# A change to a kernel

A Trainium2 kernel in Tile for eight cores. Each change is traced through the code before it is run; then its result is given, and at the end why.

## The inputs

From the reference program:

~~~python
kernel_name = 'mk_conv_seq_d1_conv_nchw384_r4_a9dfc2'
~~~

The reference program's inputs, by name, type and shape, before any split over the cores:

~~~text
x: bfloat16 [32, 96, 56, 56]
L0_conv_g1: bfloat16 [96]
L0_conv_b1: bfloat16 [96]
L0_conv_w_qkv: bfloat16 [96, 288]
L0_conv_b_qkv: bfloat16 [288]
L0_conv_w_proj: bfloat16 [96, 96]
L0_conv_b_proj: bfloat16 [96]
L0_conv_g2: bfloat16 [96]
L0_conv_b2: bfloat16 [96]
L0_conv_w_fc1: bfloat16 [96, 192]
L0_conv_b_fc1: bfloat16 [192]
L0_conv_w_fc2: bfloat16 [192, 96]
L0_conv_b_fc2: bfloat16 [96]
~~~

## The kernel

This version passes the check below.

~~~python
import numpy as np
import concourse.bass as bass
import concourse.tile as tile
from concourse import mybir
from concourse.libnrt import (
    PhysicalAddress,
    get_dma_mask_from_physical,
    logical_to_physical_core_id,
)
BF = mybir.dt.bfloat16
F32 = mybir.dt.float32
I32 = mybir.dt.int32
ACT = mybir.ActivationFunctionType
ALU = mybir.AluOpType
N_IMG = 4
C = 96
T = 3136
HP = 1792
BT = 392
PRE = "L0_conv_"
def input_shard_spec():
    return {"x": (("core_a", "core_b", "hbm"), None, None, None)}
def _constants():
    eye = np.eye(128, dtype=np.float32)
    center = np.eye(96, dtype=np.float32) - 1.0 / 96.0
    onehot = np.zeros((96, 7), np.float32)
    onehot[:, 3] = 1.0
    hmask = np.zeros((96, 4), np.float32)
    for p in range(96):
        hmask[p, (p // 8) % 4] = 1.0
    mj = np.zeros((96, 3, 64), np.float32)
    mi = np.zeros((96, 3, 4, 49), np.float32)
    reg = np.zeros((3, 49), np.int64)
    for r in range(7):
        for c in range(7):
            reg[0, r * 7 + c] = int(c >= 4)
            reg[1, r * 7 + c] = int(r >= 4)
            reg[2, r * 7 + c] = 2 * int(r >= 4) + int(c >= 4)
    for g in range(3):
        for t in range(3):
            for k in range(4):
                ind = (reg[t] == k).astype(np.float32)
                if not ind.any():
                    continue
                mj[32 * g + k, t, :49] = -100.0 * (1.0 - ind)
                mi[32 * g + k, t, :, :] = ind[None, :]
    return eye, center, onehot, hmask, mj.reshape(96, -1), mi.reshape(96, -1)
def kernel(tc, ins, outs):
    nc = tc.nc
    x_in = ins["x"]
    out = outs[0]
    P = lambda k: ins[PRE + k]
    stage = nc.dram_tensor("stage_in", [7, N_IMG, 2, C, T // 2], BF)
    from contextlib import ExitStack
    with ExitStack() as es:
        es.enter_context(nc.allow_low_precision(reason="bf16 activations"))
        const = es.enter_context(tc.tile_pool(name="const", bufs=1))
        sb = es.enter_context(tc.tile_pool(name="sb", bufs=2))
        dr = es.enter_context(tc.tile_pool(name="dr", bufs=2, space=bass.MemoryType.DRAM))
        psS = es.enter_context(tc.tile_pool(name="psS", bufs=2, space=bass.MemoryType.PSUM))
        psM = es.enter_context(tc.tile_pool(name="psM", bufs=4, space=bass.MemoryType.PSUM))
        def mm_psum(parts=128, cols=512, dt=F32):
            return psM.tile([parts, cols], dt, name="mm", tag="mm")
        xn = []
        for n in range(N_IMG):
            t = sb.tile([C, 56, 56], BF, name="xn")
            nc.sync.dma_start(out=t[:, 0:53, :], in_=x_in[n, :, 3:56, :])
            nc.sync.dma_start(out=t[:, 53:56, :], in_=x_in[n, :, 0:3, :])
            xn.append(t)
        eye, center, onehot, hmask, mj, mi = _constants()
        def const_load(name, arr, dt):
            src = nc.inline_tensor(arr, name=name + "_src")
            t = const.tile(list(arr.shape), dt, name=name)
            nc.gpsimd.dma_start(t[:], src[:])
            return t
        identb = const_load("identb", eye, BF)
        centf = const_load("centf", center, F32)
        oneh = const_load("oneh", onehot, BF)
        hm = const_load("hm", hmask, F32)
        mjt = const_load("mjt", mj, BF)
        mit = const_load("mit", mi, BF)
        def col_load(key, lo, hi):
            t16 = const.tile([hi - lo, 1], BF, name=f"{key}{lo}_h")
            nc.scalar.dma_start(out=t16[:], in_=P(key)[lo:hi].rearrange("(c o) -> c o", o=1))
            t = const.tile([hi - lo, 1], F32, name=f"{key}{lo}_f")
            nc.vector.tensor_copy(out=t[:], in_=t16[:])
            return t16, t
        wqkv_b = const.tile([C, 288], BF, name="wqkv_b")
        nc.scalar.dma_start(out=wqkv_b[:], in_=P("w_qkv")[:, :])
        wp = const.tile([C, C], BF, name="wp")
        nc.scalar.dma_start(out=wp[:], in_=P("w_proj")[:, :])
        w1_b = const.tile([C, 192], BF, name="w1_b")
        nc.scalar.dma_start(out=w1_b[:], in_=P("w_fc1")[:, :])
        w2a = const.tile([128, C], BF, name="w2a")
        nc.scalar.dma_start(out=w2a[:], in_=P("w_fc2")[0:128, :])
        w2b = const.tile([128, 2, C], BF, name="w2b")
        nc.vector.memset(w2b[:], 0.0)
        nc.scalar.dma_start(out=w2b[0:64, 0, :], in_=P("w_fc2")[128:192, :])
        nc.scalar.dma_start(out=w2b[64:128, 1, :], in_=P("w_fc2")[128:192, :])
        g1h, g1 = col_load("g1", 0, 96)
        b1h, b1 = col_load("b1", 0, 96)
        g2h, g2 = col_load("g2", 0, 96)
        b2h, b2 = col_load("b2", 0, 96)
        _, bq = col_load("b_qkv", 0, 96)
        _, bk = col_load("b_qkv", 96, 192)
        _, bv = col_load("b_qkv", 192, 288)
        _, bp = col_load("b_proj", 0, 96)
        _, bf1a = col_load("b_fc1", 0, 128)
        bf1b16 = const.tile([128, 1], BF, name="bf1b16")
        for h in range(2):
            nc.scalar.dma_start(out=bf1b16[64 * h:64 * h + 64, :],
                                in_=P("b_fc1")[128:192].rearrange("(c o) -> c o", o=1))
        _, bf2 = col_load("b_fc2", 0, 96)
        epsc = const.tile([128, 1], F32, name="epsc")
        nc.vector.memset(epsc[:], 1e-5)
        wgf = const.tile([C, 288], F32, name="wgf")
        nc.vector.tensor_scalar(out=wgf[:], in0=wqkv_b[:], scalar1=g1[:], scalar2=None, op0=ALU.mult)
        ps = mm_psum()
        nc.tensor.matmul(ps[0:96, 0:288], lhsT=centf[:], rhs=wgf[:], start=True, stop=True)
        wq = const.tile([C, 96], BF, name="wq")
        nc.vector.tensor_scalar(out=wq[:], in0=ps[0:96, 0:96], scalar1=8 ** -0.5, scalar2=None, op0=ALU.mult)
        wkv = const.tile([C, 192], BF, name="wkv")
        nc.vector.tensor_copy(out=wkv[:], in_=ps[0:96, 96:288])
        w1f = const.tile([C, 192], F32, name="w1f")
        nc.vector.tensor_scalar(out=w1f[:], in0=w1_b[:], scalar1=g2[:], scalar2=None, op0=ALU.mult)
        ps = mm_psum()
        nc.tensor.matmul(ps[0:96, 0:192], lhsT=centf[:], rhs=w1f[:], start=True, stop=True)
        w1 = const.tile([C, 192], BF, name="w1")
        nc.vector.tensor_copy(out=w1[:], in_=ps[0:96, 0:192])
        ps = mm_psum()
        for i in range(3):
            nc.tensor.matmul(ps[0:96, 2 * i:2 * i + 1], lhsT=wqkv_b[:, 96 * i:96 * i + 96], rhs=b1h[:],
                             start=True, stop=True)
        nc.tensor.matmul(ps[0:128, 8:9], lhsT=w1_b[:, 0:128], rhs=b2h[:], start=True, stop=True)
        nc.tensor.matmul(ps[0:64, 10:11], lhsT=w1_b[:, 128:192], rhs=b2h[:], start=True, stop=True)
        nc.tensor.matmul(ps[64:128, 10:11], lhsT=w1_b[:, 128:192], rhs=b2h[:], start=True, stop=True)
        qb = const.tile([C, 1], F32, name="qb")
        nc.vector.tensor_scalar(out=qb[:], in0=ps[0:96, 0:1], scalar1=bq[:], scalar2=8 ** -0.5,
                                op0=ALU.add, op1=ALU.mult)
        kb = const.tile([C, 1], F32, name="kb")
        nc.vector.tensor_scalar(out=kb[:], in0=ps[0:96, 2:3], scalar1=bk[:], scalar2=None, op0=ALU.add)
        vb = const.tile([C, 1], F32, name="vb")
        nc.vector.tensor_scalar(out=vb[:], in0=ps[0:96, 4:5], scalar1=bv[:], scalar2=None, op0=ALU.add)
        fb1a = const.tile([128, 1], F32, name="fb1a")
        nc.vector.tensor_scalar(out=fb1a[:], in0=ps[:, 8:9], scalar1=bf1a[:], scalar2=None, op0=ALU.add)
        fb1b = const.tile([128, 1], F32, name="fb1b")
        nc.vector.tensor_tensor(out=fb1b[:], in0=ps[:, 10:11], in1=bf1b16[:], op=ALU.add)
        wpf = const.tile([C, C], F32, name="wpf")
        nc.vector.tensor_copy(out=wpf[:], in_=wp[:])
        ps = mm_psum()
        nc.tensor.matmul(ps[0:96, 0:1], lhsT=wpf[:], rhs=vb[:], start=True, stop=True)
        pb = const.tile([C, 1], F32, name="pb")
        nc.vector.tensor_scalar(out=pb[:], in0=ps[0:96, 0:1], scalar1=bp[:], scalar2=None, op0=ALU.add)
        NB = 3
        kpads, vbds, pts = [], [], []
        for i in range(NB):
            t = const.tile([C, 8, 64], BF, name=f"kpad{i}")
            nc.gpsimd.memset(t[:], 0.0)
            kpads.append(t)
            t = const.tile([128, 4, 2, 12, 9], BF, name=f"vbd{i}")
            nc.gpsimd.memset(t[:], 0.0)
            nc.gpsimd.memset(t[0:49, :, 0, :, 8:9], 1.0)
            nc.gpsimd.memset(t[64:113, :, 1, :, 8:9], 1.0)
            vbds.append(t)
        NPT = 6
        for i in range(NPT):
            t = const.tile([128, 4 * 196 + 16], BF, name=f"pt{i}")
            nc.gpsimd.memset(t[:, 784:800], 1.0)
            pts.append(t)
        xss = []
        for i in range(2):
            t = const.tile([C, T + 16], BF, name=f"xs{i}")
            nc.gpsimd.memset(t[:, T:T + 16], 0.0)
            xss.append(t)
        def padded(name, num):
            ts = []
            for i in range(num):
                t = const.tile([C, 2, HP], BF, name=f"{name}{i}")
                nc.gpsimd.memset(t[:, :, 1568:HP], 0.0)
                ts.append(t)
            return ts
        xwp = padded("xw", 3)
        fp = padded("f", 2)
        xs2s = [const.tile([C, T], BF, name=f"xs2_{i}") for i in range(2)]
        qbds = []
        for i in range(2):
            t = const.tile([C, 4, T], BF, name=f"qbd{i}")
            (nc.vector if i == 0 else nc.gpsimd).memset(t[:], 0.0)
            qbds.append(t)
        ones = const.tile([C, 1], BF, name="ones")
        nc.vector.memset(ones[:], 1.0)
        def layernorm(src, dst, halves):
            nh = len(halves)
            nc_ = 14 * nh
            h0 = halves[0]
            x2 = sb.tile([C, nh, HP], BF, name=f"x2{nh}", bufs=3 - nh)
            for k in range(nh):
                nc.vector.tensor_tensor(out=x2[:, k], in0=src[:, h0 + k], in1=src[:, h0 + k], op=ALU.mult)
                yield
            st = mm_psum()
            for part, sv in enumerate((src[:, h0:h0 + nh], x2[:])):
                for k in range(nh):
                    v = sv[:, k].rearrange("p (a c) -> p c a", c=14)
                    for c in range(14):
                        col = part * nc_ + k * 14 + c
                        nc.tensor.matmul(st[:, col:col + 1], lhsT=v[:, c, :], rhs=ones[:], start=True, stop=True)
            ms = sb.tile([128, 56], F32, name="ms")
            nc.vector.tensor_scalar(out=ms[:, 0:2 * nc_], in0=st[:, 0:2 * nc_], scalar1=1.0 / 96, scalar2=None,
                                    op0=ALU.mult)
            yield
            var = sb.tile([128, 28], F32, name="var")[:, 0:nc_]
            sq = sb.tile([128, 28], F32, name="sq")[:, 0:nc_]
            y = sb.tile([128, 28], F32, name="y")[:, 0:nc_]
            r = sb.tile([128, 28], BF, name="rr")[:, 0:nc_]
            nc.vector.tensor_tensor(out=sq, in0=ms[:, 0:nc_], in1=ms[:, 0:nc_], op=ALU.mult)
            nc.vector.tensor_tensor(out=var, in0=ms[:, nc_:2 * nc_], in1=sq, op=ALU.subtract)
            nc.vector.tensor_scalar(out=var, in0=var, scalar1=0.0, scalar2=1e-5, op0=ALU.max, op1=ALU.add)
            nc.vector.tensor_scalar(out=y.bitcast(I32), in0=var.bitcast(I32), scalar1=1, scalar2=None,
                                    op0=ALU.logical_shift_right)
            nc.vector.tensor_scalar(out=y.bitcast(I32), in0=y.bitcast(I32), scalar1=-1.0,
                                    scalar2=float(0x5F3759DF), op0=ALU.mult, op1=ALU.add)
            for it in range(3):
                nc.vector.tensor_tensor(out=sq, in0=y, in1=y, op=ALU.mult)
                nc.vector.scalar_tensor_tensor(out=sq, in0=sq, scalar=-0.5, in1=var, op0=ALU.mult, op1=ALU.mult)
                nc.vector.scalar_tensor_tensor(out=r if it == 2 else y, in0=sq, scalar=1.5, in1=y,
                                               op0=ALU.add, op1=ALU.mult)
            rd = dr.tile([nh, 112, 14], BF, name=f"rd{nh}")
            nc.sync.dma_start(out=rd[:].rearrange("h p c -> p h c"),
                              in_=r[0:112].rearrange("p (h c) -> p h c", h=nh))
            rb = sb.tile([C, nh, 1568], BF, name=f"rb{nh}", bufs=3 - nh)
            nc.sync.dma_start(out=rb[:], in_=rd[:].rearrange("h p c -> (h p c)").partition_broadcast(C))
            yield
            yield
            for k in range(nh):
                q = slice((h0 + k) * 1568, (h0 + k) * 1568 + 1568)
                nc.vector.tensor_tensor(out=dst[:, q], in0=src[:, h0 + k, 0:1568], in1=rb[:, k], op=ALU.mult)
                yield
        def permute(n):
            xw = xwp[n % 3]
            ds = [xw[:, h, 0:1568].rearrange("p (wr wc r c) -> p wr wc r c", wr=4, wc=8, r=7) for h in range(2)]
            s = xn[n][:].rearrange("p (wr r) c -> p wr r c", r=7)
            for wr in range(8):
                o_ = ds[wr // 4][:, wr % 4, 0:7].rearrange("p w r c -> p r w c")
                i_ = s[:, wr, :, 3:52].rearrange("p r (w c) -> p r w c", c=7)
                if n == 0 and wr % 2:
                    nc.vector.tensor_copy(out=o_, in_=i_)
                else:
                    nc.gpsimd.tensor_copy(out=o_, in_=i_)
                if wr % 2:
                    yield
            for h in range(2):
                nc.gpsimd.tensor_copy(out=ds[h][:, :, 7, :, 0:4], in_=s[:, 4 * h:4 * h + 4, :, 52:56])
                nc.gpsimd.tensor_copy(out=ds[h][:, :, 7, :, 4:7], in_=s[:, 4 * h:4 * h + 4, :, 0:3])
            yield
        cnt = {"b": 0, "pt": 0}
        def qproj(n, xs):
            qt = sb.tile([C, T], BF, name="qt", bufs=1)
            for b in range(8):
                ps = mm_psum()
                nc.tensor.matmul(ps[0:96, 0:BT], lhsT=wq[:], rhs=xs[:, b * BT:b * BT + BT], start=True, stop=True)
                nc.scalar.activation(out=qt[:, b * BT:(b + 1) * BT], in_=ps[0:96, 0:BT], func=ACT.Identity,
                                     bias=qb[:])
                if b % 4 == 3:
                    hs = slice((b - 3) * BT, (b + 1) * BT)
                    for r in range(4):
                        for g in range(3):
                            rows = slice(32 * g + 8 * r, 32 * g + 8 * r + 8)
                            nc.sync.dma_start(out=qbds[n % 2][rows, r, hs], in_=qt[rows, hs])
                yield
        WINS = [[(dp * 4 + y), (dp * 4 + 2 + y)] for dp in range(2) for y in range(2)]
        kps, vs, ops, ons, ots, ptg = {}, {}, {}, {}, {}, {}
        def kv(i):
            n, wr = divmod(i, 8)
            xs, t0 = xss[n % 2], wr * BT
            kp, vbd = kpads[i % NB], vbds[i % NB]
            ps = mm_psum()
            nc.tensor.matmul(ps[0:96, 0:BT], lhsT=wkv[:, 0:96], rhs=xs[:, t0:t0 + BT], start=True, stop=True)
            nc.vector.tensor_copy(out=kp[:, :, 0:49], in_=ps[0:96, 0:BT].rearrange("p (w j) -> p w j", j=49))
            ps = mm_psum()
            for pr in range(4):
                for w in range(2):
                    win = WINS[pr][w]
                    nc.tensor.matmul(ps[64 * w:64 * w + 64, 96 * pr:96 * pr + 96],
                                     lhsT=xs[:, t0 + win * 49:t0 + win * 49 + 64], rhs=wkv[:, 96:192],
                                     start=True, stop=True)
            for w in range(2):
                s = slice(64 * w, 64 * w + 49)
                (nc.vector.tensor_copy if w else nc.scalar.copy)(
                    out=vbd[s, :, w, :, 0:8], in_=ps[s, 0:384].rearrange("p (a h d) -> p a h d", a=4, h=12))
        def scores(i, g):
            n, wr = divmod(i, 8)
            qbd, t0, kp = qbds[n % 2], wr * BT, kpads[i % NB]
            S = psS.tile([128, 2, 512], F32, name="S")
            gs = slice(32 * g, 32 * g + 32)
            for pr in range(4):
                for w in range(2):
                    win = WINS[pr][w]
                    o = S[64 * w:64 * w + 64, pr // 2, (pr % 2) * 196:(pr % 2) * 196 + 196]
                    mt = (1 if wr == 7 else -1) if win < 7 else (2 if wr == 7 else 0)
                    nc.tensor.matmul(o, lhsT=kp[gs, win, :], rhs=qbd[gs, :, t0 + win * 49:t0 + win * 49 + 49],
                                     start=True, stop=(mt < 0))
                    if mt >= 0:
                        nc.tensor.matmul(o, lhsT=mjt[gs, mt * 64:mt * 64 + 64],
                                         rhs=mit[gs, mt * 196:mt * 196 + 196], start=False, stop=True)
            pt = pts[(3 * i + g) % NPT]
            nc.scalar.activation(out=pt[:, 0:784].rearrange("p (a c) -> p a c", a=2), in_=S[:, :, 0:392],
                                 func=ACT.Exp)
            ptg[i, g] = pt
        def pv(i, g):
            if g == 0:
                ops[i] = mm_psum()
            ov = ops[i][:, 0:432].rearrange("p (a w h e) -> p a w h e", a=2, w=2, h=12)
            for dp in range(2):
                for h in range(4 * g, 4 * g + 4):
                    for y in range(2):
                        pr = dp * 2 + y
                        c0 = pr * 196 + (h % 4) * 49
                        nc.tensor.matmul(ov[64 * y:64 * y + 64, dp, :, h, :], lhsT=ptg[i, g][:, c0:c0 + 64],
                                         rhs=vbds[i % NB][:, pr, :, h, :], start=True, stop=True)
        def norm(i):
            o2 = ops.pop(i)[:, 0:432].rearrange("p (b e) -> p b e", e=9)
            rs = sb.tile([128, 48], F32, name="rs", bufs=3)
            nc.vector.reciprocal(out=rs[:].rearrange("p (b o) -> p b o", o=1), in_=o2[:, :, 8:9])
            on = sb.tile([128, 4, 96], BF, name="on", bufs=3)
            nc.vector.tensor_tensor(out=on[:].rearrange("p a (h d) -> p (a h) d", d=8), in0=o2[:, :, 0:8],
                                    in1=rs[:].rearrange("p (b o) -> p b o", o=1).to_broadcast([128, 48, 8]),
                                    op=ALU.mult)
            ons[i] = on
        def transp(i):
            pt_ = mm_psum(128, 512, BF)
            on = ons.pop(i)
            for a in range(4):
                nc.tensor.transpose(pt_[0:96, 128 * a:128 * a + 128], on[:, a, :], identb[:])
            ot = sb.tile([C, BT], BF, name="ot", bufs=3)
            nc.scalar.copy(out=ot[:].rearrange("p (w i) -> p w i", i=49),
                           in_=pt_[0:96, :].rearrange("p (w i) -> p w i", i=64)[:, :, 0:49])
            ots[i] = ot
        def proj(i):
            n, wr = divmod(i, 8)
            hs = (wr // 4, slice(wr % 4 * BT, wr % 4 * BT + BT))
            ps = mm_psum()
            nc.tensor.matmul(ps[0:96, 0:BT], lhsT=wp[:], rhs=ots.pop(i)[:], start=True, stop=True)
            nc.vector.scalar_tensor_tensor(out=fp[n % 2][:, hs[0], hs[1]], in0=ps[0:96, 0:BT], scalar=pb[:],
                                           in1=xwp[n % 3][:, hs[0], hs[1]], op0=ALU.add, op1=ALU.add)
        def ln2(n, half):
            yield from layernorm(fp[n % 2], xs2s[n % 2], [half])
        def mlp(n, half):
            f, xs2 = fp[n % 2], xs2s[n % 2]
            ow = sb.tile([C, 28, 56], BF, name="ow")
            h1s, h2s = {}, {}
            def up(bp2):
                t0 = half * 1568 + bp2 * 784
                hb = mm_psum()
                for k in range(2):
                    ha = mm_psum()
                    nc.tensor.matmul(ha[:, 0:BT], lhsT=w1[:, 0:128], rhs=xs2[:, t0 + k * BT:t0 + k * BT + BT],
                                     start=True, stop=True)
                    nc.tensor.matmul(hb[64 * k:64 * k + 64, 0:BT], lhsT=w1[:, 128:192],
                                     rhs=xs2[:, t0 + k * BT:t0 + k * BT + BT], start=True, stop=True)
                    h1 = sb.tile([128, BT], BF, name="h1", bufs=4)
                    nc.scalar.activation(out=h1[:], in_=ha[:, 0:BT], func=ACT.Gelu, bias=fb1a[:])
                    h1s[bp2, k] = h1
                h2 = sb.tile([128, BT], BF, name="h2", bufs=2)
                nc.scalar.activation(out=h2[:], in_=hb[:, 0:BT], func=ACT.Gelu, bias=fb1b[:])
                h2s[bp2] = h2
            def down(bp2):
                for k in range(2):
                    tt = bp2 * 784 + k * BT
                    ps = mm_psum()
                    nc.tensor.matmul(ps[0:96, 0:BT], lhsT=w2a[:], rhs=h1s[bp2, k][:], start=True, stop=False)
                    nc.tensor.matmul(ps[0:96, 0:BT], lhsT=w2b[:, k, :], rhs=h2s[bp2][:], start=False, stop=True)
                    o = sb.tile([C, BT], BF, name="o", bufs=3)
                    nc.vector.scalar_tensor_tensor(out=o[:], in0=ps[0:96, 0:BT], scalar=bf2[:],
                                                   in1=f[:, half, tt:tt + BT], op0=ALU.add, op1=ALU.add)
                    lr = (bp2 * 2 + k) * 7
                    d = ow[:, lr:lr + 7, :]
                    sv = o[:].rearrange("p (w r c) -> p r w c", w=8, r=7)
                    nc.gpsimd.tensor_copy(out=d[:, :, 3:52].rearrange("p r (w c) -> p r w c", c=7),
                                          in_=sv[:, :, 0:7, :])
                    nc.gpsimd.tensor_copy(out=d[:, :, 52:56], in_=sv[:, :, 7, 0:4])
                    nc.gpsimd.tensor_copy(out=d[:, :, 0:3], in_=sv[:, :, 7, 4:7])
            up(0)
            yield
            up(1)
            yield
            down(0)
            yield
            down(1)
            emit_out(n, half, ow)
        groups = [list(range(8))]
        tcc = es.enter_context(tc.collective(replica_groups=groups, shared_outs=[stage[:]], sems=2 * N_IMG))
        def rows_out(imgs, half):
            if half == 0:
                return [((0, 28), (3, 31))]
            return [((0, 25), (31, 56)), ((25, 28), (0, 3))]
        def emit_out(n, half, ow):
            ch = n * 2 + half
            if ow is not None:
                for (a0, a1), (i0, i1) in rows_out(n, half):
                    nc.sync.dma_start(out=out[n, :, i0:i1, :], in_=ow[:, a0:a1, :])
            for arm in tc.SwitchCoreId([mybir.EngineType.Pool, mybir.EngineType.SP], n=256):
                rank = arm.logical % 8
                base = arm.logical - rank
                phys = [logical_to_physical_core_id(base + r, arm.node_id_4) for r in range(8)]
                pa = PhysicalAddress.from_phys(phys[0], node_id=arm.node_id_4)
                if rank:
                    if ow is not None:
                        tcc.remote_dma(stage[rank - 1, n, half], ow[:].rearrange("p a b -> p (a b)"),
                                       remote_sem=tcc.sems[ch], pid=pa.pnc, routing_id=pa.rid,
                                       dma_engine_mask=get_dma_mask_from_physical(phys[rank], phys[0]))
                elif ch > 0:
                    if ch == 1:
                        tcc.wait_entry_barrier(synchronizes=[stage[:]])
                    pn, ph = divmod(ch - 1, 2)
                    inc = sum(bin(get_dma_mask_from_physical(phys[r], phys[0])).count("1") for r in range(1, 8))
                    tcc.wait_inc(tcc.sems[ch - 1], inc, acquire=[stage[:, pn, ph]])
                    for (a0, a1), (i0, i1) in rows_out(pn, ph):
                        dst = out[:, :, i0:i1, :].rearrange("(r m) c a b -> m c r (a b)", m=4)[pn, :, 1:8, :]
                        src = stage[:, pn, ph, :, a0 * 56:a1 * 56].rearrange("r c t -> c r t")
                        nc.sync.dma_start(out=dst, in_=src)
        def prep(n):
            yield from layernorm(xwp[n % 3], xss[n % 2], [0, 1])
            yield from qproj(n, xss[n % 2])
        def drain(g):
            for _ in g:
                pass
        def step(g, k=1):
            for _ in range(k):
                next(g, None)
        NBAND = 8 * N_IMG
        prev_half = []
        def slot(i, extra):
            live = i < NBAND
            if live:
                scores(i, 0)
            if i:
                pv(i - 1, 2)
                norm(i - 1)
            if i + 1 < NBAND:
                kv(i + 1)
            if live:
                scores(i, 1)
            extra()
            if i:
                transp(i - 1)
            if live:
                pv(i, 0)
                scores(i, 2)
            extra()
            if i:
                proj(i - 1)
            if live:
                pv(i, 1)
        with tc.manual_schedule(engines={mybir.EngineType.Activation, mybir.EngineType.PE, mybir.EngineType.DVE}):
            drain(permute(0))
            drain(prep(0))
            drain(permute(1))
            kv(0)
            nxt = iter(())
            lns = iter(())
            for i in range(NBAND + 1):
                n, b = divmod(i, 8)
                if b == 0 and n + 1 < N_IMG:
                    nxt = prep(n + 1)
                if b == 1 and n + 2 < N_IMG:
                    drain(permute(n + 2))
                lns = ln2(n, 0) if b == 5 else ln2(n - 1, 1) if b == 1 and n else lns
                def extra():
                    step(nxt)
                    step(lns)
                slot(i, extra)
                if b == 7 and n < N_IMG:
                    drain(nxt)
                if b == 4 and n:
                    drain(lns)
                    drain(mlp(n - 1, 1))
                if b == 7 and n < N_IMG:
                    drain(lns)
                    drain(mlp(n, 0))
            drain(ln2(N_IMG - 1, 1))
            drain(mlp(N_IMG - 1, 1))
            emit_out(N_IMG, 0, None)
~~~

## The check

Each version is built for the chip and then run in the instruction-level simulator with its race detector on. The run must end, and the outputs must be finite and agree with the reference within bounds. A version can fail by a data race, a semaphore race, a deadlock, NaN or inf, wrong values, a read of memory that it has not written, or a refusal by the build. The simulator fills memory that was never written with NaN and refuses most reads of bytes that still belong to an earlier tile. Tile gives a tile its slot at its first write; tiles of one tag take their slots in the order in which the code first writes them, while other ready work may be reordered; a deadlock over slots is found when the kernel is built.

## Change 1, to the kernel above

~~~diff
--- before.py
+++ after.py
@@ -27,7 +27,7 @@
     onehot[:, 3] = 1.0
     hmask = np.zeros((96, 4), np.float32)
     for p in range(96):
-        hmask[p, (p // 8) % 4] = 1.0
+        hmask[p, p % 4] = 1.0
     mj = np.zeros((96, 3, 64), np.float32)
     mi = np.zeros((96, 3, 4, 49), np.float32)
     reg = np.zeros((3, 49), np.int64)
@@ -86,7 +86,17 @@
             nc.vector.tensor_copy(out=t[:], in_=t16[:])
             return t16, t
         wqkv_b = const.tile([C, 288], BF, name="wqkv_b")
-        nc.scalar.dma_start(out=wqkv_b[:], in_=P("w_qkv")[:, :])
+        wqkv_n = const.tile([C, 288], BF, name="wqkv_n")
+        nc.scalar.dma_start(out=wqkv_n[:], in_=P("w_qkv")[:, :])
+        bq_n = const.tile([1, 96], BF, name="bq_n")
+        nc.scalar.dma_start(out=bq_n[:], in_=P("b_qkv")[0:96].rearrange("(o c) -> o c", o=1))
+        bq_p = const.tile([1, 96], BF, name="bq_p")
+        one1 = const.tile([1, 1], BF, name="one1")
+        nc.vector.memset(one1[:], 1.0)
+        for o_, i_ in ((wqkv_b[:, 0:96], wqkv_n[:, 0:96]), (wqkv_b[:, 96:192], wqkv_n[:, 96:192]), (bq_p[:], bq_n[:])):
+            nc.vector.tensor_copy(out=o_.rearrange("p (g d r) -> p g d r", g=3, d=8),
+                                  in_=i_.rearrange("p (g r d) -> p g d r", g=3, d=8))
+        nc.vector.tensor_copy(out=wqkv_b[:, 192:288], in_=wqkv_n[:, 192:288])
         wp = const.tile([C, C], BF, name="wp")
         nc.scalar.dma_start(out=wp[:], in_=P("w_proj")[:, :])
         w1_b = const.tile([C, 192], BF, name="w1_b")
@@ -101,8 +111,6 @@
         b1h, b1 = col_load("b1", 0, 96)
         g2h, g2 = col_load("g2", 0, 96)
         b2h, b2 = col_load("b2", 0, 96)
-        _, bq = col_load("b_qkv", 0, 96)
-        _, bk = col_load("b_qkv", 96, 192)
         _, bv = col_load("b_qkv", 192, 288)
         _, bp = col_load("b_proj", 0, 96)
         _, bf1a = col_load("b_fc1", 0, 128)
@@ -128,17 +136,14 @@
         w1 = const.tile([C, 192], BF, name="w1")
         nc.vector.tensor_copy(out=w1[:], in_=ps[0:96, 0:192])
         ps = mm_psum()
-        for i in range(3):
-            nc.tensor.matmul(ps[0:96, 2 * i:2 * i + 1], lhsT=wqkv_b[:, 96 * i:96 * i + 96], rhs=b1h[:],
-                             start=True, stop=True)
+        nc.tensor.matmul(ps[0:96, 0:1], lhsT=wqkv_b[:, 0:96], rhs=b1h[:], start=True, stop=False)
+        nc.tensor.matmul(ps[0:96, 0:1], lhsT=bq_p[:], rhs=one1[:], start=False, stop=True)
+        nc.tensor.matmul(ps[0:96, 4:5], lhsT=wqkv_b[:, 192:288], rhs=b1h[:], start=True, stop=True)
         nc.tensor.matmul(ps[0:128, 8:9], lhsT=w1_b[:, 0:128], rhs=b2h[:], start=True, stop=True)
         nc.tensor.matmul(ps[0:64, 10:11], lhsT=w1_b[:, 128:192], rhs=b2h[:], start=True, stop=True)
         nc.tensor.matmul(ps[64:128, 10:11], lhsT=w1_b[:, 128:192], rhs=b2h[:], start=True, stop=True)
         qb = const.tile([C, 1], F32, name="qb")
-        nc.vector.tensor_scalar(out=qb[:], in0=ps[0:96, 0:1], scalar1=bq[:], scalar2=8 ** -0.5,
-                                op0=ALU.add, op1=ALU.mult)
-        kb = const.tile([C, 1], F32, name="kb")
-        nc.vector.tensor_scalar(out=kb[:], in0=ps[0:96, 2:3], scalar1=bk[:], scalar2=None, op0=ALU.add)
+        nc.vector.tensor_scalar(out=qb[:], in0=ps[0:96, 0:1], scalar1=8 ** -0.5, scalar2=None, op0=ALU.mult)
         vb = const.tile([C, 1], F32, name="vb")
         nc.vector.tensor_scalar(out=vb[:], in0=ps[0:96, 4:5], scalar1=bv[:], scalar2=None, op0=ALU.add)
         fb1a = const.tile([128, 1], F32, name="fb1a")
@@ -185,11 +190,10 @@
         qbds = []
         for i in range(2):
             t = const.tile([C, 4, T], BF, name=f"qbd{i}")
-            (nc.vector if i == 0 else nc.gpsimd).memset(t[:], 0.0)
             qbds.append(t)
         ones = const.tile([C, 1], BF, name="ones")
         nc.vector.memset(ones[:], 1.0)
-        def layernorm(src, dst, halves):
+        def layernorm(src, dst, halves, fast=False):
             nh = len(halves)
             nc_ = 14 * nh
             h0 = halves[0]
@@ -212,18 +216,24 @@
             sq = sb.tile([128, 28], F32, name="sq")[:, 0:nc_]
             y = sb.tile([128, 28], F32, name="y")[:, 0:nc_]
             r = sb.tile([128, 28], BF, name="rr")[:, 0:nc_]
-            nc.vector.tensor_tensor(out=sq, in0=ms[:, 0:nc_], in1=ms[:, 0:nc_], op=ALU.mult)
-            nc.vector.tensor_tensor(out=var, in0=ms[:, nc_:2 * nc_], in1=sq, op=ALU.subtract)
-            nc.vector.tensor_scalar(out=var, in0=var, scalar1=0.0, scalar2=1e-5, op0=ALU.max, op1=ALU.add)
-            nc.vector.tensor_scalar(out=y.bitcast(I32), in0=var.bitcast(I32), scalar1=1, scalar2=None,
-                                    op0=ALU.logical_shift_right)
-            nc.vector.tensor_scalar(out=y.bitcast(I32), in0=y.bitcast(I32), scalar1=-1.0,
-                                    scalar2=float(0x5F3759DF), op0=ALU.mult, op1=ALU.add)
-            for it in range(3):
-                nc.vector.tensor_tensor(out=sq, in0=y, in1=y, op=ALU.mult)
-                nc.vector.scalar_tensor_tensor(out=sq, in0=sq, scalar=-0.5, in1=var, op0=ALU.mult, op1=ALU.mult)
-                nc.vector.scalar_tensor_tensor(out=r if it == 2 else y, in0=sq, scalar=1.5, in1=y,
-                                               op0=ALU.add, op1=ALU.mult)
+            eng = nc.vector if fast else nc.gpsimd
+            eng.tensor_tensor(out=sq, in0=ms[:, 0:nc_], in1=ms[:, 0:nc_], op=ALU.mult)
+            eng.tensor_tensor(out=var, in0=ms[:, nc_:2 * nc_], in1=sq, op=ALU.subtract)
+            eng.tensor_scalar(out=var, in0=var, scalar1=0.0, scalar2=1e-5, op0=ALU.max, op1=ALU.add)
+            eng.tensor_scalar(out=y.bitcast(I32), in0=var.bitcast(I32), scalar1=-0.5,
+                              scalar2=float(0x5F3759DF), op0=ALU.mult, op1=ALU.add)
+            if not fast:
+                eng.tensor_scalar(out=var, in0=var, scalar1=-0.5, scalar2=None, op0=ALU.mult)
+            for it in range(2):
+                o = r if it == 1 else y
+                eng.tensor_tensor(out=sq, in0=y, in1=y, op=ALU.mult)
+                if fast:
+                    eng.scalar_tensor_tensor(out=sq, in0=sq, scalar=-0.5, in1=var, op0=ALU.mult, op1=ALU.mult)
+                    eng.scalar_tensor_tensor(out=o, in0=sq, scalar=1.5, in1=y, op0=ALU.add, op1=ALU.mult)
+                else:
+                    eng.tensor_tensor(out=sq, in0=sq, in1=var, op=ALU.mult)
+                    eng.tensor_scalar(out=sq, in0=sq, scalar1=1.5, scalar2=None, op0=ALU.add)
+                    eng.tensor_tensor(out=o, in0=sq, in1=y, op=ALU.mult)
             rd = dr.tile([nh, 112, 14], BF, name=f"rd{nh}")
             nc.sync.dma_start(out=rd[:].rearrange("h p c -> p h c"),
                               in_=r[0:112].rearrange("p (h c) -> p h c", h=nh))
@@ -260,12 +270,15 @@
                 nc.tensor.matmul(ps[0:96, 0:BT], lhsT=wq[:], rhs=xs[:, b * BT:b * BT + BT], start=True, stop=True)
                 nc.scalar.activation(out=qt[:, b * BT:(b + 1) * BT], in_=ps[0:96, 0:BT], func=ACT.Identity,
                                      bias=qb[:])
-                if b % 4 == 3:
+                cs = slice(b * BT, b * BT + BT)
+                if n == 0:
+                    for r in range(4):
+                        nc.vector.tensor_scalar(out=qbds[0][:, r, cs], in0=qt[:, cs], scalar1=hm[:, r:r + 1],
+                                                scalar2=None, op0=ALU.mult)
+                elif b % 4 == 3:
                     hs = slice((b - 3) * BT, (b + 1) * BT)
                     for r in range(4):
-                        for g in range(3):
-                            rows = slice(32 * g + 8 * r, 32 * g + 8 * r + 8)
-                            nc.sync.dma_start(out=qbds[n % 2][rows, r, hs], in_=qt[rows, hs])
+                        nc.sync.dma_start(out=qbds[n % 2][r::4, r, hs], in_=qt[r::4, hs])
                 yield
         WINS = [[(dp * 4 + y), (dp * 4 + 2 + y)] for dp in range(2) for y in range(2)]
         kps, vs, ops, ons, ots, ptg = {}, {}, {}, {}, {}, {}
@@ -357,10 +370,10 @@
                                      start=True, stop=True)
                     nc.tensor.matmul(hb[64 * k:64 * k + 64, 0:BT], lhsT=w1[:, 128:192],
                                      rhs=xs2[:, t0 + k * BT:t0 + k * BT + BT], start=True, stop=True)
-                    h1 = sb.tile([128, BT], BF, name="h1", bufs=4)
+                    h1 = sb.tile([128, BT], BF, name="h1", bufs=8)
                     nc.scalar.activation(out=h1[:], in_=ha[:, 0:BT], func=ACT.Gelu, bias=fb1a[:])
                     h1s[bp2, k] = h1
-                h2 = sb.tile([128, BT], BF, name="h2", bufs=2)
+                h2 = sb.tile([128, BT], BF, name="h2", bufs=4)
                 nc.scalar.activation(out=h2[:], in_=hb[:, 0:BT], func=ACT.Gelu, bias=fb1b[:])
                 h2s[bp2] = h2
             def down(bp2):
@@ -379,14 +392,7 @@
                                           in_=sv[:, :, 0:7, :])
                     nc.gpsimd.tensor_copy(out=d[:, :, 52:56], in_=sv[:, :, 7, 0:4])
                     nc.gpsimd.tensor_copy(out=d[:, :, 0:3], in_=sv[:, :, 7, 4:7])
-            up(0)
-            yield
-            up(1)
-            yield
-            down(0)
-            yield
-            down(1)
-            emit_out(n, half, ow)
+            return up, down, ow
         groups = [list(range(8))]
         tcc = es.enter_context(tc.collective(replica_groups=groups, shared_outs=[stage[:]], sems=2 * N_IMG))
         def rows_out(imgs, half):
@@ -419,64 +425,84 @@
                         src = stage[:, pn, ph, :, a0 * 56:a1 * 56].rearrange("r c t -> c r t")
                         nc.sync.dma_start(out=dst, in_=src)
         def prep(n):
-            yield from layernorm(xwp[n % 3], xss[n % 2], [0, 1])
+            yield from layernorm(xwp[n % 3], xss[n % 2], [0, 1], fast=(n == 0))
             yield from qproj(n, xss[n % 2])
         def drain(g):
             for _ in g:
                 pass
-        def step(g, k=1):
-            for _ in range(k):
-                next(g, None)
         NBAND = 8 * N_IMG
-        prev_half = []
-        def slot(i, extra):
+        def slot(i, extra, ups):
             live = i < NBAND
+            ups = list(ups)
+            while ups:
+                ups.pop(0)()
             if live:
                 scores(i, 0)
-            if i:
+            if 0 <= i - 1 < NBAND:
                 pv(i - 1, 2)
                 norm(i - 1)
+            if 0 <= i - 2:
+                proj(i - 2)
             if i + 1 < NBAND:
                 kv(i + 1)
             if live:
                 scores(i, 1)
+                pv(i, 0)
             extra()
-            if i:
+            if live:
+                scores(i, 2)
+            if 0 <= i - 1 < NBAND:
                 transp(i - 1)
             if live:
-                pv(i, 0)
-                scores(i, 2)
+                pv(i, 1)
             extra()
-            if i:
-                proj(i - 1)
-            if live:
-                pv(i, 1)
         with tc.manual_schedule(engines={mybir.EngineType.Activation, mybir.EngineType.PE, mybir.EngineType.DVE}):
             drain(permute(0))
-            drain(prep(0))
+            p0 = prep(0)
+            for _ in range(7):
+                next(p0, None)
+            kv(0)
+            p0n = 0
             drain(permute(1))
-            kv(0)
-            nxt = iter(())
-            lns = iter(())
-            for i in range(NBAND + 1):
+            nc.gpsimd.memset(qbds[1][:], 0.0)
+            work = []
+            pending = []
+            def queue(g, start):
+                work.append([start, g])
+            queue(p0, 0)
+            for i in range(NBAND + 2):
                 n, b = divmod(i, 8)
                 if b == 0 and n + 1 < N_IMG:
-                    nxt = prep(n + 1)
+                    queue(prep(n + 1), i)
                 if b == 1 and n + 2 < N_IMG:
                     drain(permute(n + 2))
-                lns = ln2(n, 0) if b == 5 else ln2(n - 1, 1) if b == 1 and n else lns
+                if b == 6 and n < N_IMG:
+                    queue(ln2(n, 0), i)
+                if b == 2 and 1 <= n < N_IMG:
+                    queue(ln2(n - 1, 1), i)
+                ups = []
+                if b == 1 and n:
+                    blk = ([(n - 2, 1)] if n > 1 else []) + [(n - 1, 0)]
+                    for it in blk:
+                        if it[0] < N_IMG:
+                            up, down, ow = mlp(*it)
+                            ups += [lambda up=up: up(0), lambda up=up: up(1)]
+                            pending += [lambda down=down: down(0),
+                                        lambda down=down, it=it, ow=ow: (down(1), emit_out(*it, ow))]
                 def extra():
-                    step(nxt)
-                    step(lns)
-                slot(i, extra)
-                if b == 7 and n < N_IMG:
-                    drain(nxt)
-                if b == 4 and n:
-                    drain(lns)
-                    drain(mlp(n - 1, 1))
-                if b == 7 and n < N_IMG:
-                    drain(lns)
-                    drain(mlp(n, 0))
+                    for w in list(work):
+                        if w[0] <= i and next(w[1], 1) == 1:
+                            work.remove(w)
+                    if pending:
+                        pending.pop(0)()
+                if ups:
+                    for w in list(work):
+                        pass
+                slot(i, extra, ups)
+            while pending:
+                pending.pop(0)()
             drain(ln2(N_IMG - 1, 1))
-            drain(mlp(N_IMG - 1, 1))
+            up, down, ow = mlp(N_IMG - 1, 1)
+            up(0), up(1), down(0), down(1)
+            emit_out(N_IMG - 1, 1, ow)
             emit_out(N_IMG, 0, None)
~~~

### Trace

1. The hunks in order.
 - `_constants`: `hmask[p, p % 4]`, loaded into `hm`.
 - Weights: `wqkv_n`, `bq_n`, `bq_p`, `one1` are new; the q and k columns are permuted into `wqkv_b`.
 - `bq`, `bk`, `kb` go away; `bq` enters PSUM column 0 by a matmul.
 - The `qbds` memsets leave the setup.
 - `layernorm` gets `fast`, two Newton trips and a Pool path.
 - `qproj`: masked vector writes for image 0, stepped-partition DMAs otherwise.
 - Tags `h1` and `h2` grow to 8 and 4 slots.
 - `mlp` returns functions.
 - `slot` is reordered, with `proj(i - 2)`.
 - The driver uses queues; `p0` is advanced seven times; a memset of `qbds[1]` is added.

2. Does the head permutation agree with the mask? Source `(g r d)` goes to `(g d r)`, so column 32g + 8r + d moves to 32g + 4d + r, and head r of a group sits where p % 4 = r. `hmask[p, p % 4]` selects exactly that, and `qbds[n % 2][r::4, r, hs]` names partitions r, r+4, ..., 24 rows. The k columns are permuted alike, so the inner products keep their pairs. The v columns are copied unpermuted by the last copy. All 288 columns of `wqkv_b` are written before `wgf` reads them.

3. Is the bias matmul sound? `bq_p` is [1, 96] and `one1` [1, 1]: one contraction row, giving 96 by 1. The first matmul has `start=True`, the second `start=False`, at the same column and with no start between them. The Trainium skill's PSUM page says a write without `first_mm` adds where the bit is set, so the bias is added. Column 4 then starts its own group and clears bits, but column 0's data stays. `qb` scales the sum, equal to the old (x + bq) * scale. Dropping `kb` matters to nobody: nothing printed reads it, and column 2 is no longer read either.

4. Does the Pool path touch PSUM? `ms` is evacuated by `nc.vector` first, and `sq`, `var`, `y`, `r` are SBUF tiles from `sb`. The start guess multiplies the integer by -0.5 and adds the constant, replacing shift and negate; rounding in fp32 disturbs only low bits of a guess. Two Newton steps leave an error of a few parts per million, below bf16. On the slow path `var` is pre-scaled by -0.5 once, after the guess has read it, and the product is y(1.5 - 0.5 var y²). Equal.

5. Who now writes `qbds[0]` before its first read? The setup loop only does `t = const.tile([C, 4, T], BF, name=f"qbd{i}")`. The single writers for image 0 are `nc.vector.tensor_scalar(out=qbds[0][:, r, cs], ...)` in `qproj`, one block of 392 columns per trip. Over eight trips and r = 0..3 they cover the whole tile, zeros included, so coverage is complete eventually. The timing needs the yields counted.

6. `layernorm(..., [0, 1], fast=True)` has nh = 2. The yields are: two in the `x2` loop (1, 2), one after `ms` (3), two bare ones after `rb` (4, 5), and two in the final multiply loop (6, 7). The driver does `for _ in range(7): next(p0, None)`. The seventh `next` ends at the yield after the k = 1 multiply. `xss[0]` is then fully written, so `kv(0)` is fed; but `qproj(0, ...)` has not begun its first trip. Only an eighth `next` would run b = 0.

7. Does anything advance `p0` before the scores? `queue(p0, 0)` only appends. At i = 0, `ups` is empty, and `slot(0, extra, [])` begins with `scores(0, 0)`. The i = 0 guards skip pv, norm and proj; then come `kv(1)`, `scores(0, 1)`, `pv(0, 0)`, and only then `extra()`. So `scores(0, 0)` issues matmuls with `rhs=qbd[gs, :, t0 + win * 49:t0 + win * 49 + 49]`, t0 = 0, win = 0, 2, and so on, over columns 0..391 of `qbds[0]`, rows 0..31. No instruction has been emitted that writes these bytes. `scores(0, 1)` does likewise for rows 32..63. The writers come later in program order, so dependency tracking can only place them after the read. PE is under the manual schedule, which offers no rescue.

8. Is the lag confined to slot 0? The two `extra()` calls of slot 0 emit b = 0 and b = 1, so `scores(1, 0)` finds columns 392..783 written, and later slots stay ahead. Only the groups 0 and 1 of band 0 read unwritten data; that suffices. The contents would be NaN in the simulator, and `Exp` would carry it on.

9. Is `qbds[1]` covered? `nc.gpsimd.memset(qbds[1][:], 0.0)` is emitted before the loop, while `prep(1)` is queued at i = 0. Its 15 yields fit 16 extras by the end of slot 7, and `scores(8, 0)` comes after. That one holds. Image 2 reuses `qbds[0]` and rewrites only the diagonal rows, the zeros having been left by image 0.

10. Does `proj(i - 2)` outlive its residual? `permute(n + 2)` is drained at b = 1. At i = 9, n = 1, it emits writes of image 3 into `xwp[0]`. Then slot 9 emits `proj(7)`, which reads `in1=xwp[0]` half 1, columns 1176..1567, as image 0's residual. Formerly `proj(7)` ran in slot 8, before the overwrite. Now it takes image 3's data: a second, finite fault, in image 0's last band.

11. The remaining places. `ots` has three slots: in slot i `proj(i - 2)` pops before `transp(i - 1)` writes. The `mm` tag at an `up`: the open `ops`, `hb` and `ha` hold three of four slots. The blocks of four pending entries queued at i = 17 and 25 each empty in two slots, before `proj` of image n writes half 1 of `fp[n % 2]` at slot 8n + 6. The emit order stays (0,0), (0,1), (1,0) and so on, matching the `ch - 1` waits.

12. Two faults stand. The read of `qbds[0]` in slot 0 is certain on every schedule and is met long before the stale residual of slot 9. Forecast: the run or the build stops at the first score matmul, on a read of never-written memory; NaN detected further on is the nearest alternative.

Verdict before the run: it reads memory that it has not written, or goes out of bounds (chance of passing: 3 in 100).

### Result

The version read memory that it had not written, or went out of bounds.

~~~text
concourse.bass_interp.WorkerFailure: Worker process crashed during simulation: 1 (exit code 1), 2 (exit code 1), 3 (exit code 1), 4 (exit code 1), 5 (exit code 1), 6 (exit code 1), 7 (exit code 1), 8 (exit code 1)
Worker 1 raised RuntimeError: Attempt to read data for sbuf tensor qbd0_272 (id: 75) accessed memory that's uninitialized
(The other workers' errors are in this exception's `raised`, and on stderr.)
~~~

## Trying a fix

Steps 5 to 7 found this fault: the uninitialized `qbd0_272` is `qbds[0]`, read by `scores(0, 0)` after seven `next(p0, None)` calls. An eighth must emit block 0. Step 10's stale `xwp[0]` needs `permute(3)` after slot 9.

~~~diff
--- before.py
+++ after.py
@@ -460,5 +460,5 @@
             drain(permute(0))
             p0 = prep(0)
-            for _ in range(7):
+            for _ in range(8):
                 next(p0, None)
             kv(0)
@@ -475,5 +475,5 @@
                 if b == 0 and n + 1 < N_IMG:
                     queue(prep(n + 1), i)
-                if b == 1 and n + 2 < N_IMG:
+                if b == 2 and n + 2 < N_IMG:
                     drain(permute(n + 2))
                 if b == 6 and n < N_IMG:
~~~

Block 0 is emitted before slot 0, and two extras per slot keep later blocks ahead of their scores. `permute(3)` now follows `proj(7)` and still precedes `prep(3)` at i = 16. No tile or slot is added; `qt` of image 1 is first written after image 0's last block. The remaining risk is a hidden fault in the Pool arithmetic, the stepped DMAs or the reordered PSUM use, which outweighs the patch's own. Chance of passing: 85 in 100.

The patched version passed the check.

The pass confirms that an eighth `next` suffices for the scores of slot 0; the patched version was not run on a chip. The patch cures the fault and keeps the change's masked writes and queues. Block 0 of `qproj` moves ahead of slot 0, and the permutes of images 2 and 3 move one slot on. No run tested the `b == 2` hunk alone, so its need rests on the code. Restoring the memset of `qbds[0]` would not mend the values.

## Why change 1 failed

A read can depend only on writes issued before it, in the code's order; this follows from how Tile records dependencies. Before the change, `drain(prep(0))` issued all of `qproj` ahead of slot 0, and the setup memset covered the bytes besides.

The second hunk rests on the same rule. A ring buffer of tiles made once and reused by index, such as `xwp[n % 3]`, may be refilled only after the code has issued the old contents' last read. Formerly `proj(7)` ran in slot 8, ahead of `permute(3)`; the changed `slot` moved it behind.

A chip would be harmed: the first scores would use whatever bytes SBUF held.

The trace in hindsight. The forecast was right, by the real cause. Steps 6 and 7 decided it, and recounted, they hold.

Step 12's alternative of NaN further on, and step 8's NaN carried on by `Exp`, are settled by the message: the read itself was refused.

Step 10's overwritten residual was not reached in the failing run. The patched version does not have it: with `b == 2` the permute is drained at i = 10, after slot 9. Its pass agrees with that reading but does not test the failing order.

To carry over. When a change drops a buffer's initial memset and leaves its filling to a generator, count the yields against the `next` calls before the first reader is issued. When a consumer moves one slot later, check the code that refills its ring buffer.
